# A change to a kernel

A Trainium2 kernel in raw Bass. Each change is traced through the code before it is run; then its result is given, and at the end why.

## The inputs

The reference program's inputs, by name, type and shape:

~~~text
x: float32 [625, 512]
src: int32 [10000]
dst: int32 [10000]
L0_gnn_W1: float32 [512, 512]
L0_gnn_b1: float32 [512]
L0_gnn_W2: float32 [512, 512]
L0_gnn_b2: float32 [512]
L0_ffn_gate_w: float32 [8, 512]
L0_ffn_gate_b: float32 [8]
L0_ffn_w1: float32 [8, 512, 2048]
L0_ffn_b1: float32 [8, 2048]
L0_ffn_w2: float32 [8, 2048, 512]
L0_ffn_b2: float32 [8, 512]
L1_gnn_W1: float32 [512, 512]
L1_gnn_b1: float32 [512]
L1_gnn_W2: float32 [512, 512]
L1_gnn_b2: float32 [512]
L1_ffn_gamma_norm: float32 [512]
L1_ffn_Wq_w: float32 [512, 16384]
L1_ffn_Wq_b: float32 [16384]
L1_ffn_Wkv_w: float32 [512, 2048]
L1_ffn_Wkv_b: float32 [2048]
L1_ffn_aw1_w: float32 [1024, 100]
L1_ffn_aw1_b: float32 [100]
L1_ffn_aw2_w: float32 [100, 100]
L1_ffn_aw2_b: float32 [100]
L1_ffn_wz_g1: float32 [16384]
L1_ffn_wz_w1: float32 [16384, 1024]
L1_ffn_wz_b1: float32 [1024]
L1_ffn_wz_g2: float32 [1024]
L1_ffn_wz_w2: float32 [1024, 512]
L1_ffn_wz_b2: float32 [512]
~~~

## The kernel

This version passes the check below. Parts that the changes do not touch are left out, as marked.

~~~python
import concourse.bass as bass
from concourse import mybir
from contextlib import ExitStack
import math
class Count:
    def __init__(self, sem):
        self.sem, self.n, self.at, self.seen = sem, 0, {}, set()
    def up(self, *key):
        assert key not in self.seen, key
        self.seen.add(key)
        self.n += 1
        self.at[key] = self.n
        return self.sem, 1
    def of(self, *key):
        return self.sem, self.at.get(key, 1) if Count.planning else self.at[key]
    planning = True
class Nothing:
    def then_inc(self, sem, n):
        return self
# ... lines 20 to 24 left out
    def wait_ge(self, sem, n):
        if self.passed.get(id(sem), 0) < n:
            self.passed[id(sem)] = n
            if self.q is not None:
                self.q.wait_ge(sem, n)
    def mm(self, o, l, r, start, stop, skip=False):
        if self.q is None:
            return Nothing()
        if skip:
            return self.q.matmul(o, l, r, start=start, stop=stop, skip_group_check=True)
        return self.q.matmul(o, l, r, start=start, stop=stop)
# ... lines 36 to 38 left out
        return Nothing() if self.q is None else self.q.tensor_tensor(out=o, in0=a, in1=b, op=op)
# ... lines 40 to 53 left out
    def act(self, o, i, f, bias=None, scale=None, acc=None):
        if self.q is None:
            return Nothing()
        kw = {}
        if bias is not None:
            kw["bias"] = bias
        if scale is not None:
            kw["scale"] = scale
        if acc is not None:
            kw["accum_out"] = acc
        return self.q.activation(o, i, f, **kw)
# ... lines 65 to 90 left out
def program(nc, I, out):
    T5, P, D, NP = 5, 125, 512, 628
# ... lines 93 to 99 left out
    with ctx:
# ... lines 101 to 117 left out
        PS = ctx.enter_context(nc.psum_tensor("PS", [128, 8, 512], f32))
        X = at("X", [P, T5, D], f32, 0)
        ident = at("ident", [128, 128], f32, after("X"))
        ones = at("ones", [128, 128], f32, after("ident"))
        SM = at("SM", [128, 512], f32, after("ones"))
        bqT = at("bqT", [128, 128], f32, after("SM"))
# ... lines 124 to 132 left out
        SCR = RAWO + 8 * 8192
        cols = [0]
        def sm(n):
# ... lines 136 to 138 left out
            return SM[0:P, c:c + n]
        dis = SM[0:P, 507:512]
# ... lines 141 to 163 left out
        for _, kind, b in sorted([(4 * b - 1, 0, b) for b in range(32)] + [(2 * r + 6, 1, r) for r in range(64)]):
# ... lines 165 to 195 left out
        TL = at("TL", [P, T5, D], f32r, after("TH"))
# ... lines 197 to 200 left out
        W2H = at("W2H", [128, 4, 512], f32r, after("TL"))
        W2L = at("W2L", [128, 4, 512], f32r, after("W2H"))
# ... lines 203 to 225 left out
        WH0, WL0, Y = [W1H, W2H], [W1L, W2L], [Y1, Y2]
# ... lines 227 to 232 left out
        row_v, row_a, row_g = count("row_v"), count("row_a"), count("row_g")
# ... lines 234 to 238 left out
        ag_done, u2_hi, u2_lo, ss_mm = count("ag_done"), count("u2_hi"), count("u2_lo"), count("ss_mm")
# ... lines 240 to 244 left out
        R = [{k: sm(5) for k in names} | {k: sm(10) for k in ("ss", "nn", "rr")} for _ in range(2)]
        S = [sm(5), sm(5)]
# ... lines 247 to 265 left out
        def v_rows(q, k):
# ... lines 267 to 270 left out
            def step(i, name):
                return i.then_inc(*row_v.up(k, name))
            def after_(*names):
                for n in names:
                    q.wait_ge(*row_v.of(k, n))
# ... lines 276 to 330 left out
            step(q.ts(c["n"], c["n"], 0.0, None, ALU.max), "n2c")
# ... lines 332 to 376 left out
        def a_rows(q, k):
# ... lines 378 to 390 left out
            q.wait_ge(*row_v.of(k, "arg"))
            q.act(c["r"], c["w"], ACT.Tanh).then_inc(*row_a.up(k, "r"))
            yield
            for t in range(T5):
                q.wait_ge(*row_v.of(k, "be"))
                q.wait_ge(*row_v.of(k, ("my", t)))
                q.act(TT[:, t, :], Y[k][:, :], ACT.Copy, scale=c["be"][:, t:t + 1]).then_inc(*row_a.up(k, "tt", t))
            yield
            q.wait_ge(*row_v.of(k, "p"))
            q.act(c["l"], c["p"], ACT.Ln).then_inc(*row_a.up(k, "ln"))
            yield
        def a_scaled(q, k):
            q.wait_ge(*row_v.of(k, "S"))
            for t in range(T5):
                q.wait_ge(*row_v.of(k, ("m", t)))
                q.act(TH[:, t, :], M[:, t, :], ACT.Copy, scale=S[k][:, t:t + 1]).then_inc(*th_done.up(k, t))
        def v_scaled(q, k):
            if k == 0:
                q.wait_ge(*row_v.of(0, "S0"))
                q.wait_ge(*row_g.of("dis"))
                q.tt(S[0], S[0], dis, ALU.mult).then_inc(*row_v.up(0, "S"))
            q.wait_ge(*row_v.of(k, "S"))
# ... lines 413 to 445 left out
        def g_gnn0(q):
# ... lines 447 to 454 left out
            q.fill(ones[:, :], 1.0)
# ... lines 456 to 462 left out
            q.wait_ge(*row_v.of(0, "ssu"))
            q.wait_ge(*row_a.of(0, "ssm", 4))
            g_power(q, R[0]["nn"], R[0]["ss"], hp[0:P, 0:10], row_g, 0, "nn")
            q.wait_ge(*row_v.of(0, "n2c"))
# ... lines 467 to 469 left out
            q.wait_ge(*row_v.of(1, "ssu"))
            q.wait_ge(*row_a.of(1, "ssm", 4))
            g_power(q, R[1]["nn"], R[1]["ss"], hp[0:P, 0:10], row_g, 1, "nn")
            q.wait_ge(*row_v.of(1, "n2c"))
# ... lines 474 to 476 left out
        def a_gnn0(q):
# ... lines 478 to 507 left out
            q.wait_ge(*row_v.of("bias", "nu"))
# ... lines 509 to 538 left out
            for h in range(2):
                q.act(W2H[:, 2 * h:2 * h + 2, :], RAW[1][:, 2 * h:2 * h + 2, :], ACT.Copy).then_inc(*wh_done.up(1, h))
# ... lines 541 to 550 left out
            for _ in a_rows(q, 1):
# ... lines 552 to 558 left out
            q.wait_ge(*row_v.of("out", "nd"))
            q.act(R3["th"], R3["nd"], ACT.Tanh).then_inc(*row_a.up("out", "th"))
            q.wait_ge(s_vec, 80)
            for _ in moe:
                pass
        def v_gnn0(q):
# ... lines 565 to 617 left out
            q.tt(R[0]["w"], ln0["rs"], ln0["rs"], ALU.mult).then_inc(*row_v.up(0, "rs2"))
            q.wait_ge(*row_v.of(0, "rs2"))
            q.stt(R[0]["ss"][:, 0:5], ln0["mv"][:, 1:10:2], float(D), R[0]["w"], ALU.mult, ALU.mult).then_inc(*row_v.up(0, "ssu"))
# ... lines 621 to 635 left out
            q.ts(bp["nu"], bp["nu"], EPS, None, ALU.max).then_inc(*row_v.up("bias", "nu"))
# ... lines 637 to 642 left out
            q.ts(bp["th"], bp["th"], MAXN, None, ALU.min).then_inc(*row_v.up("bias", "th"))
            q.rcp(bp["rn"], bp["nu"]).then_inc(*row_v.up("bias", "rn"))
            q.wait_ge(*row_v.of("bias", "rn"))
            q.tt(bp["y2"], bp["th"], bp["th"], ALU.mult)
            q.tt(bp["cc"], bp["th"], bp["rn"], ALU.mult).then_inc(*row_v.up("bias", "cc"))
            q.wait_ge(*row_v.of("bias", "cc"))
            for k in range(2):
                q.ts(Y[k][:, :], Y[k][:, :], bp["cc"][:, k:k + 1], None, ALU.mult).then_inc(*row_v.up("bias", "Y", k))
            for c in range(42, 48):
                ends(c)
            for m in range(T5):
                quotient(0, m)
            for c in range(48, 52):
                ends(c)
            q.wait_ge(*row_v.of("bias", "Y", 1))
            rows = v_rows(q, 0)
            for t in range(T5):
                next(rows)
                ends(52 + 2 * t)
                ends(53 + 2 * t)
            for c in range(62, 80):
                next(rows, None)
                ends(c)
            for _ in rows:
                pass
            for m in range(T5):
                apart(m)
            for m in range(2):
                q.wait_ge(*ch_done.of(m))
                q.tt(CL[:, m, :], CT[:, m, :], CH[:, m, :].bitcast(f32), ALU.subtract).then_inc(*cl_v.up(m))
            q.wait_ge(*deg_mm.of())
            q.cp(dis, PS[0:P, 5, 0:5]).then_inc(*dis_v.up("deg"))
            v_scaled(q, 0)
            for m in range(2, T5):
                q.wait_ge(*ch_done.of(m))
                q.tt(CL[:, m, :], CT[:, m, :], CH[:, m, :].bitcast(f32), ALU.subtract).then_inc(*cl_v.up(m))
            for h in range(2):
                w_low(1, h)
            for f in range(4):
                q.wait_ge(*u2_hi.of("u", f))
                q.tt(halves(UL[:, f, :]), pair(f), halves(UH[:, f, :]).bitcast(f32), ALU.subtract).then_inc(*u2_lo.up(f))
            rows = v_rows(q, 1)
            for t in range(4):
                next(rows)
            q.wait_ge(*ss_mm.of())
            q.cp(R[1]["ss"][:, 0:5], PS[0:P, 7, 0:5]).then_inc(*row_v.up(1, "ssu"))
            for _ in rows:
                pass
            v_scaled(q, 1)
            moe = v_moe(q)
            next(moe)
            q.wait_ge(*row_g.of("out", "n"))
            q.tt(R3["nd"], R3["n"], dis, ALU.mult).then_inc(*row_v.up("out", "nd"))
            q.ts(R3["rn"], R3["n"], EPS, None, ALU.max).then_inc(*row_v.up("out", "max"))
            q.wait_ge(*row_v.of("out", "max"))
            q.rcp(R3["rn"], R3["rn"]).then_inc(*row_v.up("out", "rn"))
            q.wait_ge(*row_v.of("out", "rn"))
            q.wait_ge(*row_a.of("out", "th"))
            q.stt(R3["cc"], R3["th"], MAXN, R3["rn"], ALU.min, ALU.mult).then_inc(*row_v.up("out", "cc"))
            q.wait_ge(*row_v.of("out", "cc"))
            for t in range(T5):
                q.stt(X[:, t, :], PS[0:P, t, :], R3["cc"][:, t:t + 1], X[:, t, :], ALU.mult, ALU.add).then_inc(*x1_done.up(t))
# ... lines 705 to 710 stand in the diff
                if js[0] == 3 and k == 1:
                    q.wait_ge(*u2_lo.of(3))
                for (l, r) in ((UH, WH0[k]), (UL, WH0[k]), (UH, WL0[k])):
                    if n == 6:
                        q.wait_ge(*wl_done.of(k, 1))
                    for j in js:
                        i = q.mm(PS[0:P, bank, :], l[:, j, P * t:P * t + P], r[:, j, :], n == 0, n == 11)
                        n += 1
            i.then_inc(*mx_done.up(k, t))
        def pe_gnn0(q):
            def part(c, m):
                return q.mm(PS[0:P, m, 0:NW], OS_[:, c % NOH, P * m:P * m + P], OD[:, c % NOH, :], False, c in (39, 79))
            def ready(c):
                q.wait_ge(*oh_v.of(c, 0))
                q.wait_ge(*(oh_a.of(c) if dst_on_act(c) else oh_v.of(c, 1)))
            def edges(c):
                ready(c)
                for m in range(T5):
                    i = part(c, m)
                    if c == 39:
                        i.then_inc(*oh_used.up(39, m))
                if c != 39:
                    i.then_inc(*oh_used.up(c))
            def begin(m):
                q.mm(PS[0:P, m, 0:NW], injl[:, :], injr[:, :], True, False)
            def loops(m):
                n = max(0, min(P, NW - P * m))
                if n:
                    q.mm(PS[0:P, m, P * m:P * m + n], id16[:, :], id16[:, 0:n], False, False, skip=True)
                if n < P:
                    o = P * m + n - NW
                    q.mm(PS[0:P, m, o:o + P - n], id16[:, :], idhi[:, n:P], False, False, skip=True)
            q.wait_ge(*const.of("inject"))
            for m in range(T5):
                begin(m)
            for c in range(22):
                edges(c)
            q.wait_ge(*const.of("ident"))
            for t in range(T5):
                q.wait_ge(*ln_u.of(0, t))
            for f in range(4):
                if f >= 2:
                    q.wait_ge(*ul_done.of(f - 2))
                for t in range(T5):
                    o = PS[:, 5 + f % 2, P * t:P * t + P] if t < 4 else PS[:, 7, P * f:P * f + P]
                    i = q.tr(o, U[:, t, 128 * f:128 * f + 128], ident[0:P, 0:P])
                i.then_inc(*ut_done.up(f))
                if f == 1:
                    edges(22)
                    edges(23)
            for c in range(24, 40):
                edges(c)
            q.wait_ge(*ul_done.of(4))
            q.wait_ge(*wh_done.of(0, 1))
            for t in range(T5):
# ... lines 766 to 768 left out
                if t == 0:
                    q.wait_ge(*edge_f.of("ident"))
                    for m in range(T5):
                        q.wait_ge(*dec_v.of(m, "h0"))
                        begin(m)
                        loops(m)
                edges(40 + 2 * t)
                edges(41 + 2 * t)
            for c in range(50, LASTC):
                edges(c)
            for m in range(T5):
                for c in range(LASTC, 80):
                    if m == 0:
                        ready(c)
                    i = part(c, m)
                i.then_inc(*oh_used.up(79, m))
            q.wait_ge(*m_done.of(4))
            for k in range(T5):
                q.wait_ge(*dec_a.of(k, "hi"))
                q.wait_ge(*dec_v.of(k, "lo"))
                for m in range(T5):
                    i = q.mm(PS[0:P, 5, m:m + 1], CT[:, k, P * m:P * m + P], ones[0:P, 0:1], k == 0 and m == 0, k == 4, skip=True)
            i.then_inc(*deg_mm.up())
            def share(f, h, l, r, start, stop, cnt):
                for k in range(T5):
                    q.wait_ge(*cnt(k))
                    i = q.mm(PS[:, 2 * f + h, 0:HALF], l[:, k, 128 * f:128 * f + 128], r[:, k, HALF * h:HALF * h + HALF], start and k == 0, stop and k == 4)
                return i
            def th(k):
                return th_done.of(0, k)
            def tl(k):
                return tl_done.of(0, k)
            for f in range(2):
                for h in range(2):
                    q.wait_ge(*ch_done.of(4))
                    share(f, h, TH, CH, True, False, th)
            for f in range(2):
                for h in range(2):
                    share(f, h, TL, CH, False, False, tl)
            for f in range(2, 4):
                for h in range(2):
                    share(f, h, TH, CH, True, False, th)
                    share(f, h, TL, CH, False, False, tl)
            for f in range(4):
                for h in range(2):
                    i = share(f, h, TH, CL, False, True, cl_v.of)
                i.then_inc(*ag_done.up(0, f))
            q.wait_ge(*wh_done.of(1, 1))
            q.wait_ge(*u2_lo.of(2))
            for t in range(T5):
                q.wait_ge(*u2_hi.of("sq", t // 2))
                pe_token_matmul(q, 1, t, t)
                if t == 1:
                    q.wait_ge(*u2_hi.of("sq", 3))
                    for tt_ in range(T5):
# ... lines 824 to 829 stand in the diff
                for (l, r) in ((CH, TH), (CH, TL), (CL, TH)):
                    for k in range(T5):
                        q.wait_ge(*tl_done.of(1, k))
                        i = q.mm(PS[0:P, t, :], l[:, k, P * t:P * t + P], r[:, k, :], n == 0, n == 14)
                        n += 1
                i.then_inc(*ag_done.up(1, t))
        cols[0] = 0
        HW = [at(f"HW{k}", [128, 2048], f32r, SCR + 8192 * k) for k in range(4)]
        LW = [at(f"LW{k}", [128, 2048], f32r, RAWO + 8192 * k) for k in range(8)]
        XFH = at("XFH", [P, T5, D], f32r, after("HW3"))
        XFL = at("XFL", [P, T5, D], f32r, after("XFH"))
        LG = at("LG", [P, T5, 8], f32, after("XFL"))
        GS = at("GS", [P, T5, 8], f32, after("LG"))
        WM = at("WM", [P, T5, 8], f32, after("GS"))
        WSP = at("WSP", [P, T5, 8, 2], f32r, after("WM"))
        c4 = at("c4", [P, 2, T5, 64], f32, after("WSP"))
        LT8 = at("LT8", [P, 64], f32, after("c4"))
        WMT = at("WMT", [8, 625], f32, after("LT8"))
        WD = at("WD", [P, T5, P], f32, after("WMT"))
        BIGM = at("BIGM", [P, P], f32, after("WD"))
        io94 = at("io94", [P, CS], f32, after("BIGM"))
        WB = at("WB", [P, 625], f32, after("io94"))
        JU = at("JU", [P, 2, 626], f16, after("WB"))
        PO2 = at("PO", [P, 2, T5, CS], f32r, after("JU"))
        PT = at("PT", [CS, 2, 625], f32r, after("PO"))
        XGH = at("XGH", [128, 2, 4 * CS], f32r, after("PT"))
        XGL = at("XGL", [128, 2, 4 * CS], f32r, after("XGH"))
        HS = at("HS", [CS, 2, D], f32, after("XGL"))
        GT = at("GT", [128, 2, 4 * CS], f32, after("HS"))
        GEH = at("GEH", [128, 8, CS], f32r, after("GT"))
        GEL = at("GEL", [128, 8, CS], f32r, after("GEH"))
        MU = at("mU", [P, T5, D], f32, after("GT"))
        OT = at("OT", [CS, D], f32, after("mU"))
        B2 = at("B2", [CS, 2, D], f32, after("OT"))
        OS = at("OS", [CS, 2, D], f32r, after("B2"))
        OSL = at("OSL", [CS, 2, D], f32r, after("OS"))
        UT = at("mUT", [128, T5, 4, P], f32, after("OT"))
# ... lines 867 to 872 stand in the diff
        xfh_done, xfl_done = count("xfh_done"), count("xfl_done")
        mut_t, mut_a, mut_v = count("mut_t"), count("mut_a"), count("mut_v")
        gate_pe, gate_a, gate_v = count("gate_pe"), count("gate_a"), count("gate_v")
        w_hi, w_lo, w_used, s_wrow = count("w_hi"), count("w_lo"), count("w_used"), sem("s_wrow")
        row_mm, row_done, rank_v = count("row_mm"), count("row_done"), count("rank_v")
        pt_t, pt_done, sw_mm, sw_v = count("pt_t"), count("pt_done"), count("sw_mm"), count("sw_v")
        ga_mm, ga_done, xg_t, xg_hi, xg_lo = count("ga_mm"), count("ga_done"), count("xg_t"), count("xg_hi"), count("xg_lo")
        hs_done, hs_t, gelu_a, gelu_v = count("hs_done"), count("hs_t"), count("gelu_a"), count("gelu_v")
        ot_v, os_hi, os_lo, co_mm, x2_done = count("ot_v"), count("os_hi"), count("os_lo"), count("co_mm"), count("x2_done")
        ln1 = dict(st=sm(30), mv=sm(10), rs=sm(5), nm=sm(5))
        m5, s5, R8 = sm(5), sm(5), sm(40)
        assert cols[0] <= 110
        rk = [SM[0:P, 110 + 20 * k:130 + 20 * k] for k in range(2)]
        sw = [SM[0:CS, 150 + 4 * k:154 + 4 * k] for k in range(2)]
        wrow = nc.dram_tensor("w_rows", (8, 625), f32, kind="Internal").ap()
        def moe_raw(m):
            return RAW[slot_of(N_MOE + m)][:, :, :].rearrange("p a b -> p (a b)")
        def split(m):
            return m % 8 < 6
        def nth(m):
            return 6 * (m // 8) + m % 8
        def chunk(i):
            return 8 * (i // 6) + i % 6
        def moe_parts(m, kk):
            c = slice(512 * kk, 512 * kk + 512)
            hi, lo = HW[nth(m) % 4][:, c], LW[slot_of(N_MOE + m)][:, c]
            return ((0, hi), (1, hi), (0, lo))
        def sp_moe(q):
            def load_b2(e):
                if e >= 2:
                    q.wait_ge(*ot_v.of(e - 2))
                q.dma(B2[:, e % 2, :], I["L0_ffn_b2"][e:e + 1, :].broadcast_to([CS, D])).then_inc(s_b2[e % 2], 16)
            def load_row(e):
                q.wait_ge(*rank_v.of(e - 1, "sum"))
                q.dma(WB[:, :], wrow[e:e + 1, :].broadcast_to([P, 625])).then_inc(s_wrow, 16)
            q.wait_ge(*gate_pe.of("lg"))
            load_b2(0)
            q.wait_ge(*gate_a.of("wmt"))
            q.dma(wrow, WMT[:, :]).then_inc(s_wrow, 16)
            q.wait_ge(s_wrow, 16)
            load_row(2)
            sp_pool(q)
            for m in range(64):
                q.wait_ge(*w_used.of(m))
                load(q, N_MOE + 8 + m)
                if m % 8 == 1 and m // 8 + 1 < NE:
                    load_b2(m // 8 + 1)
                if m % 8 == 6 and m // 8 + 3 < NE:
                    load_row(m // 8 + 3)
        def g_moe(q):
            q.wait_ge(*x1_done.of(4))
            g_layernorm(q, ln1, ln_stat, ln_pow, 1)
            q.fill(LT8[:, :], 1.0)
            q.fill(BIGM[:, :], 1.0)
            q.iota(io94[:, :], [[1, CS]]).then_inc(*mconst.up("one"))
# ... lines 928 to 932 left out
        def a_moe(q):
            def weights(i):
# ... lines 935 to 944 left out
                for h in range(2):
                    c = slice(1024 * h, 1024 * h + 1024)
                    q.act(HW[i % 4][:, c], raw[:, c], ACT.Copy).then_inc(*w_hi.up(m, h))
# ... lines 948 to 956 left out
                q.act(MU[:, t, :], X[:, t, :], ACT.Identity, bias=ln1["nm"][:, t:t + 1], scale=ln1["rs"][:, t:t + 1]).then_inc(*xfh_done.up(t, "u"))
            rows(0)
            rows(1)
            q.wait_ge(*gate_v.of("sub"))
            q.act(LG[:, :, :], LG[:, :, :], ACT.Exp).then_inc(*gate_a.up("exp"))
            for t in range(2, T5):
                rows(t)
            for t in range(T5):
                q.wait_ge(*xfh_done.of(t, "u"))
                q.act(XFH[:, t, :], MU[:, t, :], ACT.Copy).then_inc(*xfh_done.up(t))
            def rank_row(e):
                q.wait_ge(*row_mm.of(e))
                if e:
                    q.wait_ge(*rank_v.of(e - 1, "sum"))
                q.act(WB[:, 0:500], PS[0:P, 4, 0:500], ACT.Copy).then_inc(*row_done.up(e))
            def dispatch(e):
                k = e % 2
                q.wait_ge(*pt_t.of(e))
                if e >= 2:
                    q.wait_ge(*co_mm.of(e - 2, 4))
                q.act(PT[:, k, 0:500], PS[0:CS, 4, 0:500], ACT.Copy)
                q.act(PT[:, k, 500:625], PS[0:CS, 5, 0:P], ACT.Copy).then_inc(*pt_done.up(e))
                q.wait_ge(*ga_mm.of(e))
                if e >= 2:
                    q.wait_ge(*os_lo.of(e - 2))
                q.act(OT[:, :], PS[0:CS, 6, :], ACT.Copy).then_inc(*ga_done.up(e))
            def gathered_T(e):
                q.wait_ge(*xg_t.of(e))
                if e >= 2:
                    q.wait_ge(*w_used.of(8 * (e - 2) + 3))
                q.act(XGH[:, e % 2, :], PS[:, 5, 0:4 * CS], ACT.Copy).then_inc(*xg_hi.up(e))
            def up(e, c):
                b = c % 2
                q.wait_ge(*w_used.of(8 * e + c))
                if 4 * e + c >= 2:
                    q.wait_ge(*hs_t.of(*divmod(4 * e + c - 2, 4)))
                q.act(HS[:, b, :], PS[0:CS, b, :], ACT.Copy).then_inc(*hs_done.up(e, c))
            def gelu(e, c):
                b = 6 + c % 2
                q.wait_ge(*hs_t.of(e, c))
                if c >= 2:
                    q.wait_ge(*gelu_v.of(e, c - 2, "lo"))
                elif e:
                    q.wait_ge(*w_used.of(8 * e - 2 + c))
                else:
                    q.wait_ge(*xfl_done.of(4))
                for j in range(4):
                    jj = 16 * e + 4 * c + j
                    g = q.act(GT[:, c % 2, CS * j:CS * j + CS], PS[:, b, CS * j:CS * j + CS], ACT.Gelu, bias=b1T[:, jj:jj + 1])
                g.then_inc(*gelu_a.up(e, c))
            def scale(e):
                k = e % 2
                q.wait_ge(*ot_v.of(e))
                q.wait_ge(*sw_v.of(e, "sum"))
                if e >= 2:
# ... lines 1012 to 1017 stand in the diff
            dispatch(0)
            gathered_T(0)
            rank_row(1)
            for e in range(NE):
                n = 6 * e
                up(e, 0)
                weights(n + 4)
                up(e, 1)
                gelu(e, 0)
                weights(n + 5)
                up(e, 2)
                gelu(e, 1)
                weights(n + 6)
                up(e, 3)
                gelu(e, 2)
                weights(n + 7)
                gelu(e, 3)
                if e + 1 < NE:
                    dispatch(e + 1)
                weights(n + 8)
                if e + 1 < NE:
                    gathered_T(e + 1)
                weights(n + 9)
                if e == NE - 1:
                    a_counts(q)
                scale(e)
        def v_moe(q):
            def weights(i):
                m = chunk(i)
                if m >= 8 * NE:
                    return
                raw, lo, hi = moe_raw(m), LW[slot_of(N_MOE + m)], HW[i % 4]
                for h in range(2):
                    c = slice(1024 * h, 1024 * h + 1024)
                    q.wait_ge(*w_hi.of(m, h))
                    q.tt(lo[:, c], raw[:, c], hi[:, c].bitcast(f32), ALU.subtract).then_inc(*w_lo.up(m, h))
            for i in range(4):
                weights(i)
            yield
            c1 = ln1
            for t in range(T5):
                q.wait_ge(*x1_done.of(t))
                q.stats(c1["st"][:, 6 * t:6 * t + 6], X[:, t, :]).then_inc(*ln_stat.up(1, "s", t))
            for t in range(T5):
                q.wait_ge(*ln_stat.of(1, "s", t))
                q.aggr(c1["mv"][:, 2 * t:2 * t + 2], c1["st"][:, 6 * t:6 * t + 6]).then_inc(*ln_stat.up(1, "a", t))
            q.wait_ge(*ln_stat.of(1, "a", 4))
            q.ts(c1["rs"], c1["mv"][:, 1:10:2], 1e-5, None, ALU.add).then_inc(*ln_stat.up(1, "e"))
            mean = c1["mv"][:, 0:10:2]
            q.wait_ge(*gate_pe.of("g"))
            q.wait_ge(s_gb, 16)
            def b8(ap):
                return ap.unsqueeze(2).broadcast_to([P, T5, 8])
            q.tt(GS[:, :, :], b8(mean), PS[0:P, 7, 0:8].unsqueeze(1).broadcast_to([P, T5, 8]), ALU.mult).then_inc(*gate_v.up("mg"))
            q.fill(rk[0][:, 0:1], 0.0)
            q.fill(rk[1][:, 0:1], 0.0).then_inc(*rank_v.up("zero"))
# ... lines 1074 to 1086 left out
            q.wait_ge(*gate_a.of("exp"))
# ... lines 1088 to 1098 left out
            q.tt(e4, a_, b_, ALU.is_equal).then_inc(*gate_v.up("eq"))
            q.wait_ge(*gate_v.of("eq"))
# ... lines 1101 to 1115 left out
            def diagonal(e):
                if e:
                    q.wait_ge(*row_mm.of(e - 1))
                for t in range(T5):
                    q.ts(WD[:, t, :], ident[0:P, 0:P], WM[:, t, e:e + 1], None, ALU.mult).then_inc(*rank_v.up(e, "wd", t))
# ... lines 1121 to 1127 left out
            def rank_tiles(e, ts_):
                k = e % 2
                if e < 2:
                    q.wait_ge(*row_done.of(e))
                    q.wait_ge(*rank_v.of(e, "tail"))
                else:
                    q.wait_ge(s_wrow, 16 * e)
                for t in ts_:
                    n, w = P * t, WM[:, t, e:e + 1]
                    if 5 * e + t:
                        q.wait_ge(*rank_v.of(*divmod(5 * e + t - 1, 5), "eq"))
# ... lines 1139 to 1141 left out
                    q.stt(JU[:, 1, 0:P], WB[:, n:n + P], w, BIGM[:, :], ALU.is_equal, ALU.mult, acc=rk[k][:, 10 + t:11 + t]).then_inc(*rank_v.up(e, t, "eq"))
            def rank_end(e):
                k = e % 2
                q.wait_ge(*rank_v.of(e, 4, "eq"))
                q.reduce(rk[k][:, 15:20], rk[k][:, 0:15].rearrange("p (a t) -> p t a", a=3), ALU.add).then_inc(*rank_v.up(e, "sum"))
                q.wait_ge(*rank_v.of(e, "sum"))
                if e >= 2:
                    q.wait_ge(*ga_mm.of(e - 2))
                for t in range(T5):
                    i = q.ts(PO2[:, k, t, :], io94[:, :], rk[k][:, 15 + t:16 + t], None, ALU.is_equal)
                i.then_inc(*rank_v.up(e, "po"))
            def row_tail(e):
                q.wait_ge(*row_mm.of(e))
                if e:
                    q.wait_ge(*rank_v.of(e - 1, "sum"))
                q.cp(WB[:, 500:625], PS[0:P, 5, 0:P]).then_inc(*rank_v.up(e, "tail"))
            def dispatch(e):
                k = e % 2
                q.wait_ge(*sw_mm.of(e))
                if e >= 2:
                    q.wait_ge(*os_hi.of(e - 2))
                q.cp(sw[k][:, 0:2], PS[0:CS, 7, 0:2]).then_inc(*sw_v.up(e, "two"))
                q.wait_ge(*sw_v.of(e, "two"))
                q.tt(sw[k][:, 2:3], sw[k][:, 0:1], sw[k][:, 1:2], ALU.add).then_inc(*sw_v.up(e, "sum"))
            def gathered_T(e):
                q.wait_ge(*xg_hi.of(e))
                q.tt(XGL[:, e % 2, :], PS[:, 5, 0:4 * CS], XGH[:, e % 2, :].bitcast(f32), ALU.subtract).then_inc(*xg_lo.up(e))
            def gelu(e, c):
                gt = GT[:, c % 2, :].rearrange("p (a b) -> p a b", a=4)
                hi, lo = GEH[:, 4 * c:4 * c + 4, :], GEL[:, 4 * c:4 * c + 4, :]
                q.wait_ge(*gelu_a.of(e, c))
                if e:
                    q.wait_ge(*w_used.of(8 * e - 4 + c))
                q.cp(hi, gt).then_inc(*gelu_v.up(e, c, "hi"))
                q.wait_ge(*gelu_v.of(e, c, "hi"))
                q.tt(lo, gt, hi.bitcast(f32), ALU.subtract).then_inc(*gelu_v.up(e, c, "lo"))
            def scale(e):
                k = e % 2
                q.wait_ge(*w_used.of(8 * e + 7))
                q.wait_ge(s_b2[k], 16 * (e // 2 + 1))
                q.wait_ge(*ga_done.of(e))
                q.wait_ge(*xg_t.of(e))
                if e + 1 < NE:
                    q.wait_ge(*xg_t.of(e + 1))
                q.tt(OT[:, :], PS[0:CS, 2, :], B2[:, k, :], ALU.add).then_inc(*ot_v.up(e))
                q.wait_ge(*os_hi.of(e))
                q.stt(OSL[:, k, :], OT[:, :], sw[k][:, 2:3], OS[:, k, :].bitcast(f32), ALU.mult, ALU.subtract).then_inc(*os_lo.up(e))
            def combine(e):
                for t in range(T5):
                    q.wait_ge(*co_mm.of(e, t))
                    if e:
                        q.wait_ge(*x2_done.of(e - 1, t))
                    q.tt(X[:, t, :], X[:, t, :], PS[0:P, 3 + t, :], ALU.add).then_inc(*x2_done.up(e, t))
            row_tail(0)
            rest(0)
            rest(1)
            q.wait_ge(*mconst.of("all"))
            q.wait_ge(*rank_v.of("zero"))
            rank_tiles(0, range(T5))
            rank_end(0)
            for t in range(2, T5):
                rest(t)
# ... lines 1204 to 1212 stand in the diff
                    combine(e - 1)
                weights(n + 4)
                gelu(e, 0)
                weights(n + 5)
                if e + 2 < NE:
                    rank_tiles(e + 2, (0, 1))
                gelu(e, 1)
                weights(n + 6)
                if e + 2 < NE:
                    rank_tiles(e + 2, (2, 3))
                weights(n + 7)
                if e + 2 < NE:
                    rank_tiles(e + 2, (4,))
                    rank_end(e + 2)
                if e + 1 < NE:
                    dispatch(e + 1)
                weights(n + 8)
                if e + 1 < NE:
                    gathered_T(e + 1)
                weights(n + 9)
                if e == NE - 1:
                    v_counts(q)
                scale(e)
            combine(NE - 1)
        def pe_moe(q):
            q.wait_ge(s_gw, 16)
            q.wait_ge(*row_v.of(1, "ssu"))
            for k in range(4):
                i = q.mm(PS[0:P, 7, 0:8], ones[:, 0:P], gwT[:, k, :], k == 0, k == 3)
            i.then_inc(*gate_pe.up("g"))
            def turned(t):
                q.wait_ge(*x1_done.of(t))
                for f in range(4):
                    i = q.tr(PS[:, ut_bank[t], P * f:P * f + P], X[:, t, 128 * f:128 * f + 128], ident[0:P, 0:P])
                i.then_inc(*mut_t.up(t))
            def gate(t):
                q.wait_ge(*mut_a.of(t))
# ... lines 1250 to 1255 stand in the diff
            for t in range(T5):
                i = gate(t)
                if t + 3 < T5:
                    turned(t + 3)
            i.then_inc(*gate_pe.up("lg"))
            free = {0: mut_a.of(2), 1: mut_a.of(3), 2: gate_v.of("xg"), 3: mut_a.of(4), 4: x1_done.of(4), 5: mut_a.of(0), 6: mut_a.of(1), 7: gate_v.of("mg")}
            def rank_row(e):
                q.wait_ge(*free[4])
                q.wait_ge(*free[5])
                for t in range(T5):
                    q.wait_ge(*rank_v.of(e, "wd", t))
                    o = PS[0:P, 4, P * t:P * t + P] if t < 4 else PS[0:P, 5, 0:P]
                    i = q.mm(o, ones[0:P, 0:P], WD[:, t, :], True, True)
                i.then_inc(*row_mm.up(e))
                free[4], free[5] = row_done.of(e), rank_v.of(e, "tail")
            def weights_T():
                q.wait_ge(*free[0])
                q.wait_ge(*free[1])
                for t in range(T5):
                    o = PS[0:8, 0, P * t:P * t + P] if t < 4 else PS[0:8, 1, 0:P]
                    i = q.tr(o, WM[:, t, :], ident[0:P, 0:P])
                i.then_inc(*gate_pe.up("wm"))
                free[0] = free[1] = gate_a.of("wmt")
            def dispatch(e):
                k = e % 2
                q.wait_ge(*rank_v.of(e, "po"))
                q.wait_ge(*free[4])
                q.wait_ge(*free[5])
                for t in range(T5):
                    o = PS[0:CS, 4, P * t:P * t + P] if t < 4 else PS[0:CS, 5, 0:P]
                    i = q.tr(o, PO2[:, k, t, :].bitcast(f32), ident[0:P, 0:P])
                i.then_inc(*pt_t.up(e))
                free[4] = free[5] = pt_done.of(e)
                q.wait_ge(*free[7])
                q.wait_ge(*gate_v.of("wsl"))
                for t in range(T5):
                    i = q.mm(PS[0:CS, 7, 0:2], PO2[:, k, t, :], WSP[:, t, e, :], t == 0, t == 4)
                i.then_inc(*sw_mm.up(e))
                free[7] = sw_v.of(e, "two")
                q.wait_ge(*free[6])
                for i, xf in enumerate((XFH, XFL)):
                    for t in range(T5):
                        q.wait_ge(*(xfl_done.of(t) if i else xfh_done.of(t)))
                        j = q.mm(PS[0:CS, 6, :], PO2[:, k, t, :], xf[:, t, :], t == 0 and i == 0, t == 4 and i == 1)
                j.then_inc(*ga_mm.up(e))
                free[6] = ga_done.of(e)
            def gathered_T(e):
                q.wait_ge(*ga_done.of(e))
                q.wait_ge(*free[5])
                for f in range(4):
                    i = q.tr(PS[:, 5, CS * f:CS * f + CS], OT[:, 128 * f:128 * f + 128], ident[0:CS, 0:CS])
                i.then_inc(*xg_t.up(e))
                free[5] = xg_lo.of(e)
            def up(e, c):
                m, b, n = 8 * e + c, c % 2, 0
                q.wait_ge(*w_lo.of(m, 1))
                q.wait_ge(*xg_lo.of(e))
                q.wait_ge(*free[b])
                for kk in range(4):
                    for (x, w) in moe_parts(m, kk):
                        i = q.mm(PS[0:CS, b, :], (XGH, XGL)[x][:, e % 2, CS * kk:CS * kk + CS], w, n == 0, n == 11)
                        n += 1
                i.then_inc(*w_used.up(m))
                free[b] = hs_done.of(e, c)
            def gelu(e, c):
                b = 6 + c % 2
                q.wait_ge(*hs_done.of(e, c))
                q.wait_ge(*free[b])
                for j in range(4):
                    i = q.tr(PS[:, b, CS * j:CS * j + CS], HS[:, c % 2, 128 * j:128 * j + 128], ident[0:CS, 0:CS])
                i.then_inc(*hs_t.up(e, c))
                free[b] = gelu_a.of(e, c)
            def down(e, c):
                m = 8 * e + 4 + c
                if split(m):
                    q.wait_ge(*w_lo.of(m, 1))
                    q.wait_ge(*gelu_v.of(e, c, "lo"))
                else:
                    q.wait_ge(*landed(N_MOE + m))
                    q.wait_ge(*gelu_a.of(e, c))
                q.wait_ge(*free[2])
                for kk in range(4):
                    if split(m):
                        for n, (x, w) in enumerate(moe_parts(m, kk)):
                            i = q.mm(PS[0:CS, 2, :], (GEH, GEL)[x][:, 4 * c + kk, :], w, c == 0 and kk == 0 and n == 0, False)
                    else:
                        i = q.mm(PS[0:CS, 2, :], GT[:, c % 2, CS * kk:CS * kk + CS], moe_raw(m)[:, 512 * kk:512 * kk + 512], False, c == 3 and kk == 3)
                i.then_inc(*w_used.up(m))
                if c == 3:
                    free[2] = ot_v.of(e)
            def combine(e):
                k = e % 2
                q.wait_ge(*os_hi.of(e))
                q.wait_ge(*pt_done.of(e))
                q.wait_ge(*os_lo.of(e))
                for t in range(T5):
                    b = 3 + t
                    q.wait_ge(*free[b])
                    q.mm(PS[0:P, b, :], PT[:, k, P * t:P * t + P], OS[:, k, :], True, False)
                    q.mm(PS[0:P, b, :], PT[:, k, P * t:P * t + P], OSL[:, k, :], False, True).then_inc(*co_mm.up(e, t))
# ... lines 1356 to 1361 stand in the diff
            for e in range(NE):
                up(e, 0)
                if e:
                    combine(e - 1)
                up(e, 1)
                gelu(e, 0)
                up(e, 2)
                gelu(e, 1)
                up(e, 3)
                gelu(e, 2)
                down(e, 0)
                gelu(e, 3)
                if e + 1 < NE:
                    dispatch(e + 1)
                down(e, 1)
                down(e, 2)
                if e + 1 < NE:
                    gathered_T(e + 1)
                down(e, 3)
            pe_keys(q, (0, 1))
            combine(NE - 1)
            pe_keys(q, (2, 3))
        PW = SCR + 103616
        aw1 = at("aw1", [128, 8, L], f32, after("OSL"))
        aw2 = at("aw2", [L + 1, L], f32, after("aw1"))
        acol = at("acol", [L, 2], f32, after("aw2"))
        bkT = at("bkT", [128, 8], f32, after("acol"))
        cols[0] = 0
        GCH = at("gCH", [P, T5, NP], f32r, SCR)
        GCL = at("gCL", [P, T5, NP], f32r, after("gCH"))
        GUH = at("gUH", [128, 4, NP], f32r, after("gCL"))
        GUL = at("gUL", [128, 4, NP], f32r, after("gUH"))
        GU = at("gU", [P, T5, D], f32, after("gUL"))
        BB = at("gB", [P, 2, D], f32, after("gU"))
        GM = at("gamma", [P, D], f32, after("gB"))
        A2H = at("A2H", [128, 4, L], f32r, after("gamma"))
        A2L = at("A2L", [128, 4, L], f32r, after("A2H"))
        GTH = at("gTH", [P, T5, D], f32r, SCR + 65632)
        GTL = at("gTL", [P, T5, D], f32r, after("gTH"))
        assert after("A2L") <= place["gTH"] - 10240
        GWH = [at(f"gWH{k}", [128, 4, 512], f32r, after("gTL") + 8192 * k) for k in range(2)]
        assert after("gWH1") <= PW
        GWL = [at(f"gWL{k}", [128, 4, 512], f32r, RAWO + 8192 * slot_of(N_GNN1 + k)) for k in range(2)]
        ln2 = dict(st=sm(30), mv=sm(10), rs=sm(5))
        kturn = [RAW[slot_of(N_TK + c)] for c in range(2)]
        s_gbias, s_aw1, s_bk, s_aw = sem("s_gbias"), sem("s_aw1"), sem("s_bk"), sem("s_aw")
        gch_done, gcl_done = count("gch_done"), count("gcl_done")
        gwh_done, gwl_done = count("gwh_done"), count("gwl_done")
        gu_mm = count("gu_mm")
        gm_mm, gm_v = count("gm_mm"), count("gm_v")
        key_a, key_mm, key_v = count("key_a"), count("key_mm"), count("key_v")
        def sp_pool(q):
            q.dma(aw1[:, :, :], I["L1_ffn_aw1_w"].rearrange("(k p) l -> p k l", p=128)).then_inc(s_aw1, 16)
            q.dma(bkT[:, :], I["L1_ffn_bk_T"]).then_inc(s_bk, 16)
            q.dma(acol[:, 0:1], I["L1_ffn_aw1_b"].rearrange("(p a) -> p a", a=1)).then_inc(s_bk, 16)
# ... lines 1417 to 1508 left out
        def pe_aggregate(q, k):
# ... lines 1510 to 1516 left out
            def bank(b):
# ... lines 1518 to 1524 left out
            for b in order[:4]:
                bank(b)
            for b in order[:4]:
                share(b, GTL, GCH, False, False, tl_done)
            for b in order[4:]:
                bank(b)
# ... lines 1531 to 1623 left out
        wsm = SM[0:L, 200:208]
        mcol = [SM[0:P, 210 + 20 * k:230 + 20 * k].rearrange("p (t c) -> p t c", t=T5) for k in range(2)]
        scol = [SM[0:P, 250 + 10 * k:255 + 10 * k] for k in range(2)]
        rcol = [SM[0:P, 255 + 10 * k:260 + 10 * k] for k in range(2)]
# ... lines 1628 to 1753 left out
        def a_ffn1(q):
# ... lines 1755 to 1781 left out
            for t in range(T5):
# ... lines 1783 to 1785 left out
                if t == 4:
                    q.act(wsm[:, 6:7], ones[0:L, 0:1], ACT.Silu).then_inc(*f_a.up("silu"))
# ... lines 1788 to 1793 left out
            q.act(wsm[:, 7:8], ones[0:L, 0:1], ACT.Exp).then_inc(*f_a.up("exp"))
# ... lines 1795 to 1863 left out
            for i in range(LAST + 1):
# ... lines 1865 to 1892 left out
                if i == LAST - 2:
                    q.act(wsm[:, 6:7], ones[0:L, 0:1], ACT.Silu).then_inc(*f_a.up("silu 2"))
# ... lines 1895 to 2096 left out
        def pe_ffn1(q):
# ... lines 2098 to 2155 left out
            for t in range(T5):
                i = q.mm(PS[0:1, 4, 0:L], ones[0:P, 0:1], W_[:, t, :], t == 0, t == 4)
# ... lines 2158 to 2248 left out
            for i in range(LAST + 1):
# ... lines 2250 to 2274 left out
                if i == LAST - 1:
# ... lines 2276 to 2278 left out
                    for t in range(T5):
                        o = PS[:, 0, P * t:P * t + P] if t < 4 else PS[:, 1, 0:P]
                        j = q.mm(o, ones[0:P, :], DG[:, t, :], True, True)
# ... lines 2282 to 2285 left out
                if i == LAST - 2:
                    q.wait_ge(*z_sum.of(NH - 1))
                    q.wait_ge(*free[1])
                    for t in range(T5):
                        j = q.mm(PS[0:P, 1, t:t + 1], ZS[:, P * t:P * t + P], ones[:, 0:1], True, True)
# ... lines 2291 to 2297 left out
            for t in range(T5):
                i = q.mm(PS[0:P, 0, t:t + 1], SQS[:, P * t:P * t + P], ones[:, 0:1], True, True)
# ... lines 2300 to 2337 left out
        def _(q):
            sync_program(Engine(q))
        @block.gpsimd
        def _(q):
            gpsimd_program(Engine(q))
        @block.scalar
        def _(q):
            scalar_program(Engine(q))
        @block.vector
        def _(q):
            vector_program(Engine(q))
        @block.tensor
        def _(q):
# ... lines 2351 to 2381 left out
~~~

## The check

Each version is built for the chip and then run in the instruction-level simulator with its race detector on. The run must end, and the outputs must be finite and agree with the reference within bounds. A version can fail by a data race, a semaphore race, a deadlock, NaN or inf, wrong values, a read of memory that it has not written, or a refusal by the build. The simulator fills memory that was never written with NaN and refuses most reads of bytes that still belong to an earlier tile.

## Change 1, to the kernel above

~~~diff
--- before.py
+++ after.py
@@ -705,6 +705,9 @@
             q.wait_ge(s_vec, 80)
             for _ in moe:
                 pass
+        def pe_busy(q, bank, tile, n):
+            for _ in range(n):
+                q.mm(PS[0:94, bank, :], tile[:, 0:94], tile[:, 0:512], True, True)
         def pe_token_matmul(q, k, t, bank):
             n = 0
             for js in (range(3), range(3, 4)):
@@ -824,6 +827,8 @@
                         for k in range(4):
                             i = q.mm(PS[0:P, 7, tt_:tt_ + 1], SQ[:, k, P * tt_:P * tt_ + P], ones[:, 0:1], k == 0, k == 3)
                     i.then_inc(*ss_mm.up())
+            q.wait_ge(*row_v.of(1, "n2c"))
+            pe_busy(q, 6, W2H[:, 0, :], 17)
             for t in range(T5):
                 q.wait_ge(*row_v.of(1, ("m", t)))
                 n = 0
@@ -867,6 +872,7 @@
         assert after("mUT") <= after("OSL") and after("GEL") <= after("mU")
         gwT = SM[:, 400:432].rearrange("p (k e) -> p k e", k=4)
         gb = SM[0:P, 432:440]
+        c1g = SM[0:P, 440:441]
         s_gw, s_gb = sem("s_gw"), sem("s_gb")
         s_b2 = [sem(f"s_b2{k}") for k in range(2)]
         mconst = count("mconst")
@@ -1012,6 +1018,7 @@
                     q.wait_ge(*co_mm.of(e - 2, 4))
                 q.act(OS[:, k, :], OT[:, :], ACT.Copy, scale=sw[k][:, 2:3]).then_inc(*os_hi.up(e))
             rank_row(0)
+            q.act(c1g, ones[0:P, 0:1], ACT.Gelu).then_inc(*gate_a.up("gelu"))
             q.wait_ge(*gate_pe.of("wm"))
             q.act(WMT[:, 0:500], PS[0:8, 0, 0:500], ACT.Copy)
             q.act(WMT[:, 500:625], PS[0:8, 1, 0:P], ACT.Copy).then_inc(*gate_a.up("wmt"))
@@ -1204,9 +1211,9 @@
             diagonal(1)
             dispatch(0)
             row_tail(1)
+            gathered_T(0)
             rank_tiles(1, range(T5))
             rank_end(1)
-            gathered_T(0)
             for e in range(NE):
                 n = 6 * e
                 if e:
@@ -1250,6 +1257,8 @@
                 for k in range(4):
                     i = q.mm(PS[0:P, 2, 8 * t:8 * t + 8], UT[:, t, k, :], gwT[:, k, :], k == 0, k == 3)
                 return i
+            q.wait_ge(*w_hi.of(0, 1))
+            pe_busy(q, 6, HW[0], 13)
             turned(0)
             turned(1)
             turned(2)
@@ -1356,6 +1365,8 @@
                     free[b] = x2_done.of(e, t)
             rank_row(0)
             weights_T()
+            q.wait_ge(*rank_v.of(0, 0, "eq"))
+            pe_busy(q, 2, HW[0], 14)
             dispatch(0)
             rank_row(1)
             gathered_T(0)
~~~

### Trace

1. Hunks in order.
 - `pe_busy`: `n` matmuls into `PS[0:94, bank, :]` from 94 and 512 columns of a tile.
 - After the k=1 token matmuls: wait `row_v (1,"n2c")`, 17 matmuls, bank 6, `W2H`.
 - `c1g = SM[0:P, 440:441]`.
 - ACT: a Gelu from `ones` into `c1g`, increment `gate_a "gelu"`.
 - Vector: `gathered_T(0)` moves ahead of `rank_tiles(1)` and `rank_end(1)`.
 - `pe_moe`: wait `w_hi (0,1)`, 13 matmuls, bank 6, `HW[0]`.
 - Before `dispatch(0)`: wait `rank_v (0,0,"eq")`, 14 matmuls, bank 2, `HW[0]`.

2. Legality. `W2H[:, 0, :]` is [128,512] f32r and `HW[0]` is [128,2048] f32r. The left operand is [128,94] and the right [128,512], so the output is [94,512] fp32, exactly one 2 KiB bank. PSUM output from TensorE is allowed. Each matmul has start and stop true, so each group opens and closes by itself.

3. Is bank 6 free at the first burst? Its last writer is `share(3, 0, ...)`, bank 2*3+0. Its readers are the u2 copies and, behind `u2_lo`, ACT's square, which raises `u2_hi ("sq", 3)`; PE waits for that at t=1, ahead of the burst. The fourth part of every k=1 token matmul is preceded by `q.wait_ge(*u2_lo.of(3))`, and `u2_lo` follows `u2_hi ("u",3)`. The square sums use bank 7, and the token products and aggregation use banks 0 to 4. Bank 6 has no reader left.

4. Can PE hang on `(1,"n2c")`? Vector reaches it through `v_rows(q, 1)`, after `mx_done(1,t)`, `ss_mm` and the GpSimd power `nn`. PE issued the matmuls behind those before the wait. The next PE step needs `("m", t)` from the same row program, so nothing upstream visibly needs the later PE work.

5. `W2H`: written by ACT with `wh_done.up(1, h)`, and PE passed `q.wait_ge(*wh_done.of(1, 1))`. Does a later tile overwrite it while the burst reads? The burst stands after `mx_done(1,4)`, so a writer waiting only for that would race. The early writes are `HW[0..3]`, SCR to SCR+32768. `W2H` comes after `TL` (10240 bytes), whose reads last until `ag_done(1,t)`. If HW reaches into `W2H` it also covers the end of `TL`, unless `W2H` begins at SCR exactly; covering `TL` would require a wait for the aggregation, which follows the burst on PE. The exact addresses and the waits of ACT's `weights` are left out. The printed lines show no race.

6. Second burst. `w_hi (0,1)` is raised by ACT after the second half of chunk 0, since chunk(0)=0. Vector's first `next(moe)` already consumes those increments before the output scaling, so they do not depend on `pe_moe`. Bank 6 is next written by `turned(1)`, later on the same in-order PE queue, and `mut_a` guards its reader. The next write to `HW[0]` is i=4: ACT's `up(0,0)` waits `w_used(0)` first, and that increment comes after both bursts.

7. Third burst, bank 2. It held the logits, and `free[2]` is `gate_v.of("xg")`. Is that read finished? `rank_v (0,0,"eq")` uses `WM`, which derives from the logits through "sub", "exp" and the comparisons; the wait follows the bank's reader. Some of those lines are left out. The next user is `down(0,0)`, whose first matmul starts a group with start true, so leftover values vanish.

8. Does this wait close a cycle? Vector needs `row_mm(0)` for `row_tail(0)`, then `rest(0)`, `rest(1)` and `row_done(0)`. PE issued `rank_row(0)` and `weights_T()` beforehand. ACT does its `rank_row(0)`, then the Gelu, then waits "wm", already issued. Only `diagonal(1)` and `dispatch(0)` on Vector come later. No cycle.

9. Moved `gathered_T(0)`. Vector waits `xg_hi(0)`; ACT needs `xg_t(0)`; PE needs `ga_done(0)` and `free[5]`, which after `rank_row(1)` is `rank_v (1,"tail")`. `row_tail(1)` still stands ahead of the move. ACT runs `dispatch(0)` and `gathered_T(0)` before `rank_row(1)`, and neither needs `rank_tiles(1)`. Had the move passed `row_tail(1)`, it would hang; it does not. `XGL` is separate from `WB`, `JU`, `rk` and `PO2`. Bank 5 is read by Vector only after ACT's read has signalled.

10. Gelu warm-up. `gate_a` gains one increment on ACT before "wmt"; `of` looks values up by key, so waits shift with it. `ones` was filled before GpSimd's `nn` work and had been used by `row_mm(0)`, which ACT has awaited. Column 440 lies past `gb` (432:440) and below `dis` (507); `sm()` here ends by 110 and printed later slices by 270. The result is never read.

11. Weighing: the riskiest new access is the `W2H` read after `mx_done(1,4)`, closed only by layout reasoning around `TL = at("TL", ...)`. Other waits close on printed lines: `w_used(0)` for `HW[0]`, `u2_lo.of(3)` with `u2_hi.of("sq", 3)` for bank 6, `row_tail(1)` for the move. The forecast is a pass, with a data race as the remaining risk.

Verdict before the run: it passes the check (chance of passing: 86 in 100).

### Result

The version passed the check. It also gave the right result on a Trainium2 chip.

## Why change 1 passed

A near version failed with a data race:

~~~text
RaceCondition: Single-core race (core 0)
READ(W2H_79) without proper synchronization with prior op WRITE(JO_81) which is Activation instruction #123, but this READ is only synchronized with Activation instructions through #114.
Prior Instruction I-2522 : ACT Activation wait:S[ag_done]>=5 out=[dt.float32@JO_81_set:[[2560, 125], [1, 512]], dt.float32@SM_52_set+348:[[512, 125], [1, 1]]] in=[dt.float32@PS_set:[[4096, 125], [1, 512]], 0, 1, 0] func=ActivationFunctionType.Square  update:S[row_a]++1
[cut]
~~~

From that version to this one:

~~~diff
--- before.py
+++ after.py
@@ -1258,5 +1258,6 @@
                     i = q.mm(PS[0:P, 2, 8 * t:8 * t + 8], UT[:, t, k, :], gwT[:, k, :], k == 0, k == 3)
                 return i
-            pe_busy(q, 6, W2H[:, 0, :], 13)
+            q.wait_ge(*w_hi.of(0, 1))
+            pe_busy(q, 6, HW[0], 13)
             turned(0)
             turned(1)
~~~

The easiest place to break is which tile the second burst reads. It stands in `pe_moe`, after all `ag_done.up(1, t)`. The near version read `W2H[:, 0, :]` there with no wait. Its message pairs that read with an Activation Square that writes `JO_81` behind `wait:S[ag_done]>=5`. `ag_done` reaches 4 from the four `up(0, f)`, so 5 is `up(1, 0)`. Past that point `JO` may overwrite the bytes of `W2H`, and TensorE was ordered only behind Activation #114, not #123.

This version reads `HW[0]` after `q.wait_ge(*w_hi.of(0, 1))`, the increment ACT attaches to its second half of `HW[0]`. The read therefore follows its producer. The next writer in that slot is i=4, and ACT reaches it only after `up(0, 0)` has waited for `w_used.of(0)`, a TensorE increment behind the bursts.

The first burst may still read `W2H`: it is issued before `up(1, 0)`, and the Trainium skill's TensorE page says matmuls complete in program order, so the count of 5 implies that its reads are done. The race rule comes from the message, the protection from the code. That `JO` shares bytes with `W2H` rests on the message; its placement is not printed.

The trace in hindsight. The forecast was right. Step 6 decided the place where the near version failed: the `w_hi` wait before, `w_used(0)` after. Step 5 is false in "The early writes are `HW[0..3]`": the message shows `JO` also written over `W2H`, by ACT at `ag_done` 5. Step 5 is also false in "unless `W2H` begins at SCR exactly": a `W2H` that begins below SCR and ends above it would overlap `HW` without `HW` covering `TL`. Step 8 is false in "Only `diagonal(1)` and `dispatch(0)` on Vector come later": `row_tail(1)` and `gathered_T(0)` come later too, which makes no cycle, because the awaited increment is already raised in `rank_tiles(0)`. Step 11 is false in "closed only by layout reasoning": the first burst precedes `ag_done.up(1, 0)`, the fifth increment, for which that Square waits. The pass settles the simulator's view of step 5's doubt about the unseen waits of `weights`. Step 7 rested partly on left-out comparison lines, and step 6's "Bank 6 is next written by `turned(1)`" on the unprinted `ut_bank`, though `6: mut_a.of(1)` in `free` fits it.

To carry over. When filler matmuls are added that read an existing tile, check for each place both the wait on that tile's producer and whether the next tile on the same bytes can be written already. The same read can be safe before a semaphore increment and a race after it.
